# A change to a kernel

A Trainium2 kernel in Tile for eight cores. Each change is traced through the code before it is run; then its result is given, and at the end why.

## The kernel

This version passes the check below.

~~~python
import numpy as np
import ml_dtypes
from concourse import mybir
BF = mybir.dt.bfloat16
F32 = mybir.dt.float32
U32 = mybir.dt.uint32
ACT = mybir.ActivationFunctionType
ALU = mybir.AluOpType
AX = mybir.AxisListType
EPS = 1e-5
GRP = [list(range(8))]
NEG = -1e30
def input_shard_spec():
    c8 = ("core_a", "core_b", "hbm")
    return {
        "x": (c8, None, None, None),
        "L0_ffn_W1": (c8, None, None),
        "L0_ffn_b1": (c8, None),
        "L0_ffn_W2": (c8, None, None),
        "L0_ffn_b2": (c8, None),
    }
CL = {}
def _consts():
    parts = []
    off = 0
    def add(name, a):
        nonlocal off
        full = np.zeros((128, a.shape[1]), np.float32)
        full[: a.shape[0]] = a
        CL[name] = (off, a.shape[1])
        off += a.shape[1]
        parts.append(full)
    add("I", np.eye(128))
    t = np.arange(72)
    n = t % 36
    b = t // 36
    p = np.arange(128)
    d = p % 16
    inv = 1.0 / 10000.0 ** (np.arange(0, 16, 2, dtype=np.float64) / 16)
    ang = n[None, :] * inv[d % 8][:, None]
    add("cos", np.cos(ang))
    add("sin", np.sin(ang) * np.where(d < 8, -1.0, 1.0)[:, None])
    hm = np.zeros((128, 8, 72))
    for h in range(8):
        hm[h * 16 : h * 16 + 16, h] = 1
    add("hm", hm.reshape(128, 576))
    k36 = np.arange(36)
    add("mS", np.where(k36[None, :] <= n[:, None], 0.0, NEG))
    add("mT", np.where((b[:, None] == b[None, :]) & (n[:, None] <= n[None, :]), 0.0, NEG))
    ip = np.zeros((72, 128))
    ip[t, b * 64 + n] = 1
    add("ip", ip)
    d36 = np.zeros((128, 36))
    bs = np.zeros((128, 2, 72))
    for bb in range(2):
        d36[bb * 64 + k36, k36] = -1
        bs[bb * 64 : bb * 64 + 64, bb] = 1
    add("d36", d36)
    add("bs", bs.reshape(128, 144))
    add("io8", np.tile(np.arange(8), (128, 1)))
    add("one", np.ones((128, 128)))
    return np.concatenate(parts, axis=1).astype(ml_dtypes.bfloat16)
def kernel(tc, ins, outs):
    nc = tc.nc
    V, G, A, T, SY = nc.vector, nc.gpsimd, nc.scalar, nc.tensor, nc.sync
    out = outs[0]
    cdat = _consts()
    cdram = nc.inline_tensor(cdat, name="cst")
    from contextlib import ExitStack
    with ExitStack() as es:
        wp = es.enter_context(tc.tile_pool(name="wp", bufs=1))
        every = wp.tile([128, 8, 144], BF, name="every")
        zall = wp.tile([128, 8, 144], BF, name="zall")
        oall = wp.tile([72, 8, 256], BF, name="oall")
        cc = es.enter_context(
            tc.collective(replica_groups=GRP, shared_outs=[every[:], zall[:], oall[:]], sems=3)
        )
        s1, s2, s3 = cc.sems
        xr = wp.tile([96, 6, 96], BF, name="xr")
        wt = wp.tile([96, 8, 256], BF, name="wt")
        cst = wp.tile([128, cdat.shape[1]], BF, name="cst_sb")
        wq = wp.tile([128, 2, 768], BF, name="wq")
        wo = wp.tile([128, 2, 256], BF, name="wo")
        w1 = wp.tile([128, 2, 1024], BF, name="w1")
        w2 = wp.tile([128, 8, 256], BF, name="w2")
        e1 = wp.tile([128, 2, 1024], BF, name="e1")
        e2 = wp.tile([128, 8, 256], BF, name="e2")
        wr = wp.tile([128, 2, 8], BF, name="wr")
        RN = {}
        off = 0
        for nm, ln in (("ln1_g", 256), ("ln1_b", 256), ("bqkv", 768), ("bo", 256), ("ln2_g", 256),
                       ("ln2_b", 256), ("b1", 1024), ("b2", 256), ("eb1", 1024), ("eb2", 256), ("br", 8)):
            RN[nm] = (off, ln)
            off += ln
        rows = {nm: wp.tile([1, ln], BF, name="row_" + nm) for nm, (o, ln) in RN.items()}
        def row(nm, a=0, n=None):
            return rows[nm][0:1, a : a + (n or RN[nm][1])]
        def ld(eng, dst, src):
            eng.dma_start(out=dst, in_=src)
        xv = ins["x"].rearrange("b c (g p) w -> b c p g w", p=16)
        for b_ in range(2):
            for c_ in range(3):
                r0 = (b_ * 3 + c_) * 16
                (SY if c_ % 2 == 0 else A).dma_start(out=xr[r0 : r0 + 16], in_=xv[b_, c_])
        ld(A, wt[:], ins["L0_tok_W"].rearrange("(i q) h -> q i h", q=96))
        ld(SY, cst[:], cdram[:, :])
        def lr(eng, nm, key):
            src = ins[key]
            ap = src[0:1, :] if len(src.shape) == 2 else src[:].unsqueeze(0)
            ld(eng, rows[nm][:], ap)
        ld(A, wq[:], ins["L0_attn_Wqkv"].rearrange("(k p) n -> p k n", p=128))
        lr(SY, "ln1_g", "L0_attn_ln1_g")
        lr(SY, "ln1_b", "L0_attn_ln1_b")
        lr(A, "bqkv", "L0_attn_bqkv")
        ld(SY, wo[:], ins["L0_attn_Wo"].rearrange("(k p) n -> p k n", p=128))
        lr(A, "bo", "L0_attn_bo")
        lr(SY, "ln2_g", "L0_attn_ln2_g")
        lr(A, "ln2_b", "L0_attn_ln2_b")
        ld(SY, w1[:], ins["L0_attn_W1"].rearrange("(k p) n -> p k n", p=128))
        lr(A, "b1", "L0_attn_b1")
        ld(A, w2[:], ins["L0_attn_W2"].rearrange("(k p) n -> p k n", p=128))
        lr(SY, "b2", "L0_attn_b2")
        lr(SY, "eb1", "L0_ffn_b1")
        lr(SY, "eb2", "L0_ffn_b2")
        lr(SY, "br", "L0_ffn_br")
        ld(SY, wr[:], ins["L0_ffn_Wr"].rearrange("(k p) n -> p k n", p=128))
        ld(SY, e1[:], ins["L0_ffn_W1"][0].rearrange("(k p) n -> p k n", p=128))
        ld(SY, e2[:], ins["L0_ffn_W2"][0].rearrange("(k p) n -> p k n", p=128))
        def C(nm, p=128):
            o, w = CL[nm]
            return cst[0:p, o : o + w]
        sp = es.enter_context(tc.tile_pool(name="sp", bufs=1))
        mhalf = sp.tile([72, 1], F32, name="mhalf")
        G.memset(mhalf[:], -0.5)
        ebase = sp.tile([72, 8], F32, name="ebase")
        G.memset(ebase[:], float(np.e))
        psA = es.enter_context(ExitStack())
        pp = psA.enter_context(tc.psum_pool(name="pp", bufs=8))
        def ps(nm, shape, dt=F32):
            return pp.tile(shape, dt, name=nm, tag="ps")
        def lnorm(i, xin, o):
            st = sp.tile([72, 6], F32, name=f"st{i}")
            mv = sp.tile([72, 2], F32, name=f"mv{i}")
            ve = sp.tile([72, 1], F32, name=f"ve{i}")
            rs = sp.tile([72, 1], F32, name=f"rs{i}")
            V.bn_stats(out=st[:], in_=xin)
            V.bn_aggr(out=mv[:], in_=st[:])
            V.tensor_scalar(out=ve[:], in0=mv[:, 1:2], scalar1=EPS, scalar2=None, op0=ALU.add)
            G.tensor_tensor(out=rs[:], in0=ve[:], in1=mhalf[:], op=ALU.pow)
            V.tensor_scalar(out=o, in0=xin, scalar1=mv[:, 0:1], scalar2=rs[:], op0=ALU.subtract, op1=ALU.mult)
        def transpose2(i, src):
            pt = ps(f"pt{i}", [128, 2, 72], BF)
            for k in range(2):
                T.transpose(pt[:, k, :], src[:, k * 128 : k * 128 + 128], C("I", 72)[:, 0:72])
            return pt
        xp = sp.tile([96, 16, 36], BF, name="xp")
        xsrc = xr[:].rearrange("p g (x w) -> p w g x", w=16)
        xdst = xp[:].rearrange("p w (g x) -> p w g x", g=6)
        V.tensor_copy(out=xdst[:, 0:9], in_=xsrc[:, 0:9])
        A.activation(out=xdst[:, 9:16], in_=xsrc[:, 9:16], func=ACT.Copy)
        xpf = xp[:].rearrange("p w s -> p (w s)")
        S = sp.tile([96, 2, 288], BF, name="S")
        for hf in range(2):
            pt = ps(f"ptx{hf}", [96, 3, 96], BF)
            for j in range(3):
                c0 = j * 192 + hf * 96
                T.transpose(pt[:, j, :], xpf[:, c0 : c0 + 96], C("I", 96)[:, 0:96])
            dst = S[:, hf, :].rearrange("p (r j) -> p j r", j=3)
            if hf == 0:
                V.tensor_copy(out=dst, in_=pt[:])
            else:
                A.activation(out=dst, in_=pt[:], func=ACT.Copy)
        hps = ps("hps", [72, 256])
        for i in range(8):
            lhs = S[:, i % 2, :].rearrange("p (n i) -> p i n", i=4)[:, i // 2, :]
            T.matmul(hps[:], lhs, wt[:, i, :], start=(i == 0), stop=(i == 7))
        h = sp.tile([72, 256], F32, name="h")
        A.activation(out=h[:], in_=hps[:], func=ACT.Copy)
        cp1 = ps("cp1", [128, 4])
        cols1 = sp.tile([128, 4], F32, name="cols1")
        one11 = C("one", 1)[:, 0:1]
        for i, (nm, k) in enumerate((("ln1_g", 0), ("ln1_g", 1), ("ln1_b", 0), ("ln1_b", 1))):
            T.matmul(cp1[:, i : i + 1], row(nm, k * 128, 128), one11, start=True, stop=True)
        V.tensor_copy(out=cols1[:], in_=cp1[:])
        cp2 = ps("cp2", [128, 14])
        cols2 = sp.tile([128, 14], F32, name="cols2")
        lst = [("ln2_g", 0), ("ln2_g", 1), ("ln2_b", 0), ("ln2_b", 1)]
        lst += [("eb1", k) for k in range(8)] + [("eb2", 0), ("eb2", 1)]
        for i, (nm, k) in enumerate(lst):
            T.matmul(cp2[:, i : i + 1], row(nm, k * 128, 128), one11, start=True, stop=True)
        V.tensor_copy(out=cols2[:], in_=cp2[:])
        wsw = sp.tile([128, 2, 512], BF, name="wsw")
        bsw = sp.tile([1, 512], BF, name="bsw")
        sv = wq[:, :, 0:512].rearrange("p k (h x e) -> p k h x e", x=2, e=8)
        dv = wsw[:].rearrange("p k (h x e) -> p k h x e", x=2, e=8)
        for k in range(2):
            for x in range(2):
                G.tensor_copy(out=dv[:, k, :, x, :], in_=sv[:, k, :, 1 - x, :])
        bv = row("bqkv", 0, 512).rearrange("p (h x e) -> p h x e", x=2, e=8)
        bd = bsw[:].rearrange("p (h x e) -> p h x e", x=2, e=8)
        for x in range(2):
            G.tensor_copy(out=bd[:, :, x, :], in_=bv[:, :, 1 - x, :])
        n1 = sp.tile([72, 256], BF, name="n1")
        lnorm(1, hps[:], n1[:])
        pt1 = transpose2(1, n1)
        nT = sp.tile([128, 2, 72], BF, name="nT")
        V.tensor_scalar(out=nT[:, 0], in0=pt1[:, 0], scalar1=cols1[:, 0:1], scalar2=cols1[:, 2:3], op0=ALU.mult, op1=ALU.add)
        A.activation(out=nT[:, 1], in_=pt1[:, 1], func=ACT.Identity, scale=cols1[:, 1:2], bias=cols1[:, 3:4])
        one72 = C("one", 1)[:, 0:72]
        qk = ps("qk", [128, 4, 72])
        sw = ps("sw", [128, 4, 72])
        for c in range(4):
            for dst, w_, b_ in ((qk, wq, row("bqkv", c * 128, 128)), (sw, wsw, bsw[:, c * 128 : c * 128 + 128])):
                T.matmul(dst[:, c], b_, one72, start=True, stop=False)
                for k in range(2):
                    T.matmul(dst[:, c], w_[:, k, c * 128 : c * 128 + 128], nT[:, k], start=False, stop=(k == 1))
        vps = ps("vps", [72, 256])
        T.matmul(vps[:], one72, row("bqkv", 512, 256), start=True, stop=False)
        for k in range(2):
            T.matmul(vps[:], nT[:, k], wq[:, k, 512:768], start=False, stop=(k == 1))
        v17 = sp.tile([72, 16, 17], BF, name="v17")
        G.memset(v17[:], 1.0)
        A.activation(out=v17[:, :, 0:16], in_=vps[:].rearrange("p (h d) -> p h d", d=16), func=ACT.Copy)
        t1 = sp.tile([128, 4, 72], BF, name="t1")
        t2 = sp.tile([128, 4, 72], BF, name="t2")
        r = sp.tile([128, 4, 72], BF, name="r")
        cosb = C("cos").unsqueeze(1).to_broadcast([128, 4, 72])
        sinb = C("sin").unsqueeze(1).to_broadcast([128, 4, 72])
        V.tensor_tensor(out=t1[:], in0=qk[:], in1=cosb, op=ALU.mult)
        V.tensor_tensor(out=t2[:], in0=sw[:], in1=sinb, op=ALU.mult)
        V.tensor_tensor(out=r[:], in0=t1[:], in1=t2[:], op=ALU.add)
        qbf = sp.tile([128, 1216], BF, name="qbf")
        G.memset(qbf[:, 1152:1216], 0.0)
        qb = qbf[:, 0:1152].rearrange("p (c h t) -> p c h t", c=2, h=8)
        hm = C("hm").rearrange("p (h t) -> p h t", t=72)
        for c in range(2):
            V.tensor_tensor(out=qb[:, c], in0=r[:, c].unsqueeze(1).to_broadcast([128, 8, 72]), in1=hm, op=ALU.mult)
        m = sp.tile([128, 16], BF, name="m")
        md = sp.tile([128, 16, 36], BF, name="md")
        for c in range(2):
            sc = ps(f"sc{c}", [128, 8, 36])
            T.matmul(sc[:], C("ip", 72), C("mS", 72).unsqueeze(1).to_broadcast([72, 8, 36]), start=True, stop=False,
                     skip_group_check=True)
            for hh in range(8):
                for b in range(2):
                    q0 = (c * 8 + hh) * 72 + b * 36
                    T.matmul(sc[b * 64 : b * 64 + 64, hh, :], qbf[:, q0 : q0 + 64],
                             r[:, 2 + c, b * 36 : b * 36 + 36], start=False, stop=True, skip_group_check=True)
            V.tensor_reduce(out=m[:, c * 8 : c * 8 + 8], in_=sc[:], axis=AX.X, op=ALU.max)
            V.tensor_tensor(out=md[:, c * 8 : c * 8 + 8], in0=m[:, c * 8 : c * 8 + 8].unsqueeze(2).to_broadcast([128, 8, 36]),
                            in1=C("d36").unsqueeze(1).to_broadcast([128, 8, 36]), op=ALU.mult)
        pT = sp.tile([72, 16, 72], BF, name="pT")
        bs = C("bs").rearrange("p (b t) -> p b t", b=2)
        for g in range(4):
            sT = ps(f"sT{g}", [72, 2, 4, 36])
            T.matmul(sT[:], C("I", 72)[:, 0:72], C("mT", 72).rearrange("p (b q) -> p b q", b=2).unsqueeze(2).to_broadcast([72, 2, 4, 36]),
                     start=True, stop=False, skip_group_check=True)
            T.matmul(sT[:], r[:, 2 + g // 2, :],
                     qb[:, g // 2, (g % 2) * 4 : (g % 2) * 4 + 4, :].rearrange("p h (b q) -> p b h q", b=2),
                     start=False, stop=False, skip_group_check=True)
            for b in range(2):
                T.matmul(sT[:, b], bs[:, b, :], md[:, g * 4 : g * 4 + 4, :], start=False, stop=True, skip_group_check=True)
            A.activation(out=pT[:, g * 4 : g * 4 + 4].rearrange("p h (b q) -> p b h q", b=2), in_=sT[:], func=ACT.Exp, scale=0.25)
        ops_ = ps("ops", [72, 16, 17])
        for hh in range(16):
            T.matmul(ops_[:, hh, :], pT[:, hh, :], v17[:, hh, :], start=True, stop=True)
        rz = sp.tile([72, 16], F32, name="rz")
        V.reciprocal(out=rz[:], in_=ops_[:, :, 16])
        on = sp.tile([72, 256], BF, name="on")
        V.tensor_tensor(out=on[:].rearrange("p (h d) -> p h d", d=16), in0=ops_[:, :, 0:16],
                        in1=rz[:].unsqueeze(2).to_broadcast([72, 16, 16]), op=ALU.mult)
        pto = transpose2(2, on)
        oT = sp.tile([128, 2, 72], BF, name="oT")
        V.tensor_copy(out=oT[:, 0], in_=pto[:, 0])
        A.activation(out=oT[:, 1], in_=pto[:, 1], func=ACT.Copy)
        xps = ps("xps", [72, 256])
        T.matmul(xps[:], one72, row("bo"), start=True, stop=False)
        for k in range(2):
            T.matmul(xps[:], oT[:, k], wo[:, k, :], start=False, stop=(k == 1))
        x1 = sp.tile([72, 256], F32, name="x1")
        V.tensor_tensor(out=x1[:], in0=xps[:], in1=h[:], op=ALU.add)
        xh = sp.tile([72, 256], F32, name="xh")
        G.tensor_tensor(out=xh[:], in0=x1[:], in1=h[:], op=ALU.add)
        n2 = sp.tile([72, 256], BF, name="n2")
        lnorm(2, x1[:], n2[:])
        pt2 = transpose2(3, n2)
        mT = sp.tile([128, 2, 72], BF, name="mT")
        V.tensor_scalar(out=mT[:, 0], in0=pt2[:, 0], scalar1=cols2[:, 0:1], scalar2=cols2[:, 2:3], op0=ALU.mult, op1=ALU.add)
        A.activation(out=mT[:, 1], in_=pt2[:, 1], func=ACT.Identity, scale=cols2[:, 1:2], bias=cols2[:, 3:4])
        gT = sp.tile([128, 8, 72], BF, name="gT")
        for g in range(2):
            gp = ps(f"gp{g}", [128, 4, 72])
            for f in range(4):
                fo = (g * 4 + f) * 128
                T.matmul(gp[:, f], row("b1", fo, 128), one72, start=True, stop=False)
                for k in range(2):
                    T.matmul(gp[:, f], w1[:, k, fo : fo + 128], mT[:, k], start=False, stop=(k == 1))
            A.activation(out=gT[:, g * 4 : g * 4 + 4], in_=gp[:], func=ACT.Gelu)
        yps = ps("yps", [72, 256])
        T.matmul(yps[:], one72, row("b2"), start=True, stop=False)
        for f in range(8):
            T.matmul(yps[:], gT[:, f], w2[:, f, :], start=False, stop=(f == 7))
        x3 = sp.tile([72, 256], F32, name="x3")
        V.tensor_tensor(out=x3[:], in0=yps[:], in1=xh[:], op=ALU.add)
        y = sp.tile([72, 256], F32, name="y")
        yb = sp.tile([72, 256], BF, name="yb")
        st = sp.tile([72, 6], F32, name="st3")
        mv = sp.tile([72, 2], F32, name="mv3")
        ve = sp.tile([72, 1], F32, name="ve3")
        rs = sp.tile([72, 1], F32, name="rs3")
        V.bn_stats(out=st[:], in_=x3[:])
        V.bn_aggr(out=mv[:], in_=st[:])
        V.tensor_scalar(out=ve[:], in0=mv[:, 1:2], scalar1=EPS, scalar2=None, op0=ALU.add)
        G.tensor_tensor(out=rs[:], in0=ve[:], in1=mhalf[:], op=ALU.pow)
        V.tensor_scalar(out=yb[:], in0=x3[:], scalar1=mv[:, 0:1], scalar2=rs[:], op0=ALU.subtract, op1=ALU.mult)
        pt3 = transpose2(4, yb)
        yT = sp.tile([128, 2, 72], BF, name="yT")
        V.tensor_copy(out=yT[:, 0], in_=pt3[:, 0])
        A.activation(out=yT[:, 1], in_=pt3[:, 1], func=ACT.Copy)
        i1 = cc.remote_dma_broadcast_einops(every[:], yT[:].rearrange("p k t -> p (k t)"), remote_sem=s1, repeat="R p f -> S p R f")
        cc.wait_inc(s1, i1, acquire=[every[:]])
        V.tensor_scalar(out=y[:], in0=x3[:], scalar1=mv[:, 0:1], scalar2=rs[:], op0=ALU.subtract, op1=ALU.mult)
        lps = ps("lps", [72, 8])
        T.matmul(lps[:], one72, row("br"), start=True, stop=False)
        for k in range(2):
            T.matmul(lps[:], yT[:, k], wr[:, k, :], start=False, stop=(k == 1))
        lg = sp.tile([72, 8], F32, name="lg")
        V.tensor_copy(out=lg[:], in_=lps[:])
        mx = sp.tile([72, 8], F32, name="mx")
        ix = sp.tile([72, 8], U32, name="ix")
        V.max(out=mx[:], in_=lg[:])
        V.max_index(out=ix[:], in_max=mx[:], in_values=lg[:])
        ixf = sp.tile([72, 1], F32, name="ixf")
        V.tensor_copy(out=ixf[:], in_=ix[:, 0:1])
        oh = sp.tile([72, 8], F32, name="oh")
        V.tensor_scalar(out=oh[:], in0=C("io8", 72), scalar1=ixf[:], scalar2=None, op0=ALU.is_equal)
        ld_ = sp.tile([72, 8], F32, name="ld_")
        V.tensor_scalar(out=ld_[:], in0=lg[:], scalar1=mx[:, 0:1], scalar2=None, op0=ALU.subtract)
        ex = sp.tile([72, 8], F32, name="ex")
        G.tensor_tensor(out=ex[:], in0=ebase[:], in1=ld_[:], op=ALU.pow)
        es_ = sp.tile([72, 1], F32, name="es_")
        V.tensor_reduce(out=es_[:], in_=ex[:], axis=AX.X, op=ALU.add)
        gt = sp.tile([72, 1], F32, name="gt")
        V.reciprocal(out=gt[:], in_=es_[:])
        gm = sp.tile([72, 8], F32, name="gm")
        V.tensor_scalar(out=gm[:], in0=oh[:], scalar1=gt[:], scalar2=None, op0=ALU.mult)
        dg = sp.tile([72, 8, 72], BF, name="dg")
        V.tensor_tensor(out=dg[:], in0=C("I", 72)[:, 0:72].unsqueeze(1).to_broadcast([72, 8, 72]),
                        in1=gm[:].unsqueeze(2).to_broadcast([72, 8, 72]), op=ALU.mult)
        gb = sp.tile([128, 8, 72], BF, name="gb")
        for g in range(2):
            gbp = ps(f"gbp{g}", [128, 4, 72])
            T.matmul(gbp[:], C("one", 72), dg[:, g * 4 : g * 4 + 4, :], start=True, stop=True)
            V.tensor_copy(out=gb[:, g * 4 : g * 4 + 4], in_=gbp[:])
        psA.close()
        with tc.psum_pool(name="pz", bufs=1) as pz, tc.psum_pool(name="ph", bufs=2) as ph:
            zp = [[pz.tile([128, 4, 72], F32, name=f"zp{d}{n}") for n in range(2)] for d in range(2)]
            ev = every[:].rearrange("p r (k t) -> p r k t", k=2)
            gE = [None] * 8
            def w2mm(f):
                for n in range(2):
                    for d in range(2):
                        T.matmul(zp[d][n][:], e2[:, f, d * 128 : d * 128 + 128], gE[f][:, n], start=(f == 0), stop=(f == 7))
            for f in range(8):
                hp = ph.tile([128, 2, 512], F32, name="hp")
                for k in range(2):
                    for n in range(2):
                        T.matmul(hp[:, n, 0:288], e1[:, k, f * 128 : f * 128 + 128], ev[:, 4 * n : 4 * n + 4, k, :],
                                 start=(k == 0), stop=(k == 1))
                gE[f] = sp.tile([128, 2, 288], BF, name=f"gE{f}")
                A.activation(out=gE[f][:], in_=hp[:, :, 0:288], func=ACT.Gelu, bias=cols2[:, 4 + f : 5 + f])
                if f > 0:
                    w2mm(f - 1)
            w2mm(7)
            zT = sp.tile([128, 8, 2, 72], BF, name="zT")
            for n in range(2):
                for d in range(2):
                    dst = zT[:, 4 * n : 4 * n + 4, d, :]
                    if d == 0:
                        V.tensor_scalar(out=dst, in0=zp[d][n][:], scalar1=cols2[:, 12 + d : 13 + d], scalar2=None, op0=ALU.add)
                    else:
                        A.activation(out=dst, in_=zp[d][n][:], func=ACT.Identity, bias=cols2[:, 12 + d : 13 + d])
            i2 = cc.remote_dma_broadcast_einops(zall[:], zT[:].rearrange("p c k t -> p c (k t)"), remote_sem=s2,
                                                rearrange="R p S f -> S p R f")
            cc.wait_inc(s2, i2, acquire=[zall[:]])
        with tc.psum_pool(name="pf", bufs=1) as pf:
            zg = sp.tile([128, 8, 2, 72], BF, name="zg")
            zv = zall[:].rearrange("p r (k t) -> p r k t", k=2)
            for k in range(2):
                V.tensor_tensor(out=zg[:, :, k, :], in0=zv[:, :, k, :], in1=gb[:], op=ALU.mult)
            fps = pf.tile([72, 256], F32, name="fps")
            for k in range(2):
                for e in range(8):
                    T.matmul(fps[:, k * 128 : k * 128 + 128], zg[:, e, k, :], C("I"), start=(e == 0), stop=(e == 7))
            x4 = sp.tile([72, 256], F32, name="x4")
            V.tensor_tensor(out=x4[:], in0=fps[:], in1=y[:], op=ALU.add)
            ob = sp.tile([72, 256], BF, name="ob")
            lnorm(4, x4[:], ob[:])
            i3 = cc.remote_dma_broadcast_einops(oall[:], ob[:], remote_sem=s3, repeat="R p f -> S p R f")
            cc.wait_inc(s3, i3, acquire=[oall[:]])
            SY.dma_start(out=out.rearrange("b n d -> (b n) d").rearrange("(r t) d -> t r d", t=72), in_=oall[:])
~~~

## The check

Each version is built for the chip and then run in the instruction-level simulator with its race detector on. The run must end, and the outputs must be finite and agree with the reference within bounds. A version can fail by a data race, a semaphore race, a deadlock, NaN or inf, wrong values, a read of memory that it has not written, or a refusal by the build. The simulator fills memory that was never written with NaN and refuses most reads of bytes that still belong to an earlier tile. Tile gives a tile its slot at its first write; tiles of one tag take their slots in the order in which the code first writes them, while other ready work may be reordered; a deadlock over slots is found when the kernel is built.

## Change 1, to the kernel above

~~~diff
--- before.py
+++ after.py
@@ -67,7 +67,9 @@
     cdat = _consts()
     cdram = nc.inline_tensor(cdat, name="cst")
     from contextlib import ExitStack
+    ET = mybir.EngineType
     with ExitStack() as es:
+        es.enter_context(tc.manual_schedule(engines={ET.PE, ET.Activation, ET.DVE}))
         wp = es.enter_context(tc.tile_pool(name="wp", bufs=1))
         every = wp.tile([128, 8, 144], BF, name="every")
         zall = wp.tile([128, 8, 144], BF, name="zall")
@@ -86,67 +88,66 @@
         e1 = wp.tile([128, 2, 1024], BF, name="e1")
         e2 = wp.tile([128, 8, 256], BF, name="e2")
         wr = wp.tile([128, 2, 8], BF, name="wr")
-        RN = {}
-        off = 0
-        for nm, ln in (("ln1_g", 256), ("ln1_b", 256), ("bqkv", 768), ("bo", 256), ("ln2_g", 256),
-                       ("ln2_b", 256), ("b1", 1024), ("b2", 256), ("eb1", 1024), ("eb2", 256), ("br", 8)):
-            RN[nm] = (off, ln)
-            off += ln
-        rows = {nm: wp.tile([1, ln], BF, name="row_" + nm) for nm, (o, ln) in RN.items()}
-        def row(nm, a=0, n=None):
-            return rows[nm][0:1, a : a + (n or RN[nm][1])]
+        rwa_ = wp.tile([128, 384], F32, name="rwa")
+        rwb_ = wp.tile([128, 512], F32, name="rwb")
+        V.memset(rwa_[:], 0.0)
+        G.memset(rwb_[:], 0.0)
+        rwa, rwb = rwa_[:].bitcast(BF), rwb_[:].bitcast(BF)
+        RA = {"L0_attn_ln1_g": 0, "L0_attn_ln1_b": 1, "L0_attn_bqkv": 2}
+        RB = {"L0_attn_bo": 0, "L0_attn_ln2_g": 1, "L0_attn_ln2_b": 2, "L0_attn_b1": 3, "L0_attn_b2": 4,
+              "L0_ffn_b1": 5, "L0_ffn_b2": 6, "L0_ffn_br": 7}
+        def C(nm, p=128):
+            o, w = CL[nm]
+            return cst[0:p, o : o + w]
+        def sel(i, n):
+            return C("I")[:, i : i + 1].to_broadcast([128, n])
         def ld(eng, dst, src):
             eng.dma_start(out=dst, in_=src)
-        xv = ins["x"].rearrange("b c (g p) w -> b c p g w", p=16)
+        def lr(eng, rw, i, key):
+            src = ins[key]
+            n = src.shape[-1]
+            ld(eng, rw[i : i + 1, 0:n], src[0:1, :] if len(src.shape) == 2 else src[:].unsqueeze(0))
+        sp = es.enter_context(tc.tile_pool(name="sp", bufs=1))
+        ebase = sp.tile([72, 8], F32, name="ebase")
+        epst = sp.tile([72, 1], F32, name="epst")
+        G.memset(epst[:], EPS)
+        G.memset(ebase[:], float(np.e))
+        v17 = sp.tile([72, 16, 17], BF, name="v17")
+        G.memset(v17[:], 1.0)
+        qbf = sp.tile([128, 1216], BF, name="qbf")
+        G.memset(qbf[:, 1152:1216], 0.0)
+        A.preload_act_table_set("natural_log_exp_and_others")
         for b_ in range(2):
-            for c_ in range(3):
-                r0 = (b_ * 3 + c_) * 16
-                (SY if c_ % 2 == 0 else A).dma_start(out=xr[r0 : r0 + 16], in_=xv[b_, c_])
+            ld(SY, xr[b_ * 48 : b_ * 48 + 48], ins["x"][b_].rearrange("c (g p) w -> c p g w", p=16))
         ld(A, wt[:], ins["L0_tok_W"].rearrange("(i q) h -> q i h", q=96))
         ld(SY, cst[:], cdram[:, :])
-        def lr(eng, nm, key):
-            src = ins[key]
-            ap = src[0:1, :] if len(src.shape) == 2 else src[:].unsqueeze(0)
-            ld(eng, rows[nm][:], ap)
-        ld(A, wq[:], ins["L0_attn_Wqkv"].rearrange("(k p) n -> p k n", p=128))
-        lr(SY, "ln1_g", "L0_attn_ln1_g")
-        lr(SY, "ln1_b", "L0_attn_ln1_b")
-        lr(A, "bqkv", "L0_attn_bqkv")
+        ld(SY, wq[:], ins["L0_attn_Wqkv"].rearrange("(k p) n -> p k n", p=128))
+        for k_, i_ in RA.items():
+            lr(G, rwa, i_, k_)
+        for k_, i_ in RB.items():
+            lr(G, rwb, i_, k_)
         ld(SY, wo[:], ins["L0_attn_Wo"].rearrange("(k p) n -> p k n", p=128))
-        lr(A, "bo", "L0_attn_bo")
-        lr(SY, "ln2_g", "L0_attn_ln2_g")
-        lr(A, "ln2_b", "L0_attn_ln2_b")
         ld(SY, w1[:], ins["L0_attn_W1"].rearrange("(k p) n -> p k n", p=128))
-        lr(A, "b1", "L0_attn_b1")
-        ld(A, w2[:], ins["L0_attn_W2"].rearrange("(k p) n -> p k n", p=128))
-        lr(SY, "b2", "L0_attn_b2")
-        lr(SY, "eb1", "L0_ffn_b1")
-        lr(SY, "eb2", "L0_ffn_b2")
-        lr(SY, "br", "L0_ffn_br")
+        ld(SY, w2[:], ins["L0_attn_W2"].rearrange("(k p) n -> p k n", p=128))
         ld(SY, wr[:], ins["L0_ffn_Wr"].rearrange("(k p) n -> p k n", p=128))
         ld(SY, e1[:], ins["L0_ffn_W1"][0].rearrange("(k p) n -> p k n", p=128))
         ld(SY, e2[:], ins["L0_ffn_W2"][0].rearrange("(k p) n -> p k n", p=128))
-        def C(nm, p=128):
-            o, w = CL[nm]
-            return cst[0:p, o : o + w]
-        sp = es.enter_context(tc.tile_pool(name="sp", bufs=1))
-        mhalf = sp.tile([72, 1], F32, name="mhalf")
-        G.memset(mhalf[:], -0.5)
-        ebase = sp.tile([72, 8], F32, name="ebase")
-        G.memset(ebase[:], float(np.e))
-        psA = es.enter_context(ExitStack())
-        pp = psA.enter_context(tc.psum_pool(name="pp", bufs=8))
+        ph1 = es.enter_context(ExitStack())
+        px = ph1.enter_context(tc.psum_pool(name="px", bufs=1))
+        pp = ph1.enter_context(tc.psum_pool(name="pp", bufs=6))
         def ps(nm, shape, dt=F32):
             return pp.tile(shape, dt, name=nm, tag="ps")
-        def lnorm(i, xin, o):
+        def lnorm(i, xin, o, table=None):
             st = sp.tile([72, 6], F32, name=f"st{i}")
             mv = sp.tile([72, 2], F32, name=f"mv{i}")
             ve = sp.tile([72, 1], F32, name=f"ve{i}")
             rs = sp.tile([72, 1], F32, name=f"rs{i}")
             V.bn_stats(out=st[:], in_=xin)
             V.bn_aggr(out=mv[:], in_=st[:])
-            V.tensor_scalar(out=ve[:], in0=mv[:, 1:2], scalar1=EPS, scalar2=None, op0=ALU.add)
-            G.tensor_tensor(out=rs[:], in0=ve[:], in1=mhalf[:], op=ALU.pow)
+            A.activation(out=ve[:], in_=mv[:, 1:2], func=ACT.Ln, bias=epst[:])
+            A.activation(out=rs[:], in_=ve[:], func=ACT.Exp, scale=-0.5)
+            if table:
+                A.preload_act_table_set(table)
             V.tensor_scalar(out=o, in0=xin, scalar1=mv[:, 0:1], scalar2=rs[:], op0=ALU.subtract, op1=ALU.mult)
         def transpose2(i, src):
             pt = ps(f"pt{i}", [128, 2, 72], BF)
@@ -160,6 +161,7 @@
         A.activation(out=xdst[:, 9:16], in_=xsrc[:, 9:16], func=ACT.Copy)
         xpf = xp[:].rearrange("p w s -> p (w s)")
         S = sp.tile([96, 2, 288], BF, name="S")
+        S2 = sp.tile([96, 2, 288], BF, name="S2")
         for hf in range(2):
             pt = ps(f"ptx{hf}", [96, 3, 96], BF)
             for j in range(3):
@@ -170,57 +172,43 @@
                 V.tensor_copy(out=dst, in_=pt[:])
             else:
                 A.activation(out=dst, in_=pt[:], func=ACT.Copy)
-        hps = ps("hps", [72, 256])
-        for i in range(8):
-            lhs = S[:, i % 2, :].rearrange("p (n i) -> p i n", i=4)[:, i // 2, :]
-            T.matmul(hps[:], lhs, wt[:, i, :], start=(i == 0), stop=(i == 7))
-        h = sp.tile([72, 256], F32, name="h")
-        A.activation(out=h[:], in_=hps[:], func=ACT.Copy)
+        X1 = px.tile([72, 256], F32, name="X1")
+        X3 = px.tile([72, 256], F32, name="X3")
+        def embed(dst, src, stop):
+            for i in (0, 2, 4, 6, 1, 3, 5, 7):
+                lhs = src[:, i % 2, :].rearrange("p (n i) -> p i n", i=4)[:, i // 2, :]
+                T.matmul(dst[:], lhs, wt[:, i, :], start=(i == 0), stop=(stop and i == 7), skip_group_check=True)
+        embed(X1, S, True)
+        G.tensor_scalar(out=S2[:], in0=S[:], scalar1=2.0, scalar2=0.0, op0=ALU.mult, op1=ALU.add)
         cp1 = ps("cp1", [128, 4])
         cols1 = sp.tile([128, 4], F32, name="cols1")
-        one11 = C("one", 1)[:, 0:1]
-        for i, (nm, k) in enumerate((("ln1_g", 0), ("ln1_g", 1), ("ln1_b", 0), ("ln1_b", 1))):
-            T.matmul(cp1[:, i : i + 1], row(nm, k * 128, 128), one11, start=True, stop=True)
+        for i in range(2):
+            for k in range(2):
+                T.matmul(cp1[:, 2 * i + k : 2 * i + k + 1], rwa[:, k * 128 : k * 128 + 128], sel(i, 1), start=True, stop=True)
+        n1 = sp.tile([72, 256], BF, name="n1")
+        lnorm(1, X1[:], n1[:])
         V.tensor_copy(out=cols1[:], in_=cp1[:])
-        cp2 = ps("cp2", [128, 14])
-        cols2 = sp.tile([128, 14], F32, name="cols2")
-        lst = [("ln2_g", 0), ("ln2_g", 1), ("ln2_b", 0), ("ln2_b", 1)]
-        lst += [("eb1", k) for k in range(8)] + [("eb2", 0), ("eb2", 1)]
-        for i, (nm, k) in enumerate(lst):
-            T.matmul(cp2[:, i : i + 1], row(nm, k * 128, 128), one11, start=True, stop=True)
-        V.tensor_copy(out=cols2[:], in_=cp2[:])
-        wsw = sp.tile([128, 2, 512], BF, name="wsw")
-        bsw = sp.tile([1, 512], BF, name="bsw")
-        sv = wq[:, :, 0:512].rearrange("p k (h x e) -> p k h x e", x=2, e=8)
-        dv = wsw[:].rearrange("p k (h x e) -> p k h x e", x=2, e=8)
-        for k in range(2):
-            for x in range(2):
-                G.tensor_copy(out=dv[:, k, :, x, :], in_=sv[:, k, :, 1 - x, :])
-        bv = row("bqkv", 0, 512).rearrange("p (h x e) -> p h x e", x=2, e=8)
-        bd = bsw[:].rearrange("p (h x e) -> p h x e", x=2, e=8)
-        for x in range(2):
-            G.tensor_copy(out=bd[:, :, x, :], in_=bv[:, :, 1 - x, :])
-        n1 = sp.tile([72, 256], BF, name="n1")
-        lnorm(1, hps[:], n1[:])
+        embed(X3, S2, False)
         pt1 = transpose2(1, n1)
         nT = sp.tile([128, 2, 72], BF, name="nT")
         V.tensor_scalar(out=nT[:, 0], in0=pt1[:, 0], scalar1=cols1[:, 0:1], scalar2=cols1[:, 2:3], op0=ALU.mult, op1=ALU.add)
         A.activation(out=nT[:, 1], in_=pt1[:, 1], func=ACT.Identity, scale=cols1[:, 1:2], bias=cols1[:, 3:4])
-        one72 = C("one", 1)[:, 0:72]
         qk = ps("qk", [128, 4, 72])
         sw = ps("sw", [128, 4, 72])
-        for c in range(4):
-            for dst, w_, b_ in ((qk, wq, row("bqkv", c * 128, 128)), (sw, wsw, bsw[:, c * 128 : c * 128 + 128])):
-                T.matmul(dst[:, c], b_, one72, start=True, stop=False)
+        for dst, swap in ((qk, False), (sw, True)):
+            for c in range(4):
+                def wcol(a):
+                    a = a[:, c * 128 : c * 128 + 128]
+                    if swap:
+                        a = a.rearrange("p (h x e) -> p h x e", x=2, e=8)[:, :, ::-1, :]
+                    return a
+                T.matmul(dst[:, c], wcol(rwa), sel(2, 72), start=True, stop=False)
                 for k in range(2):
-                    T.matmul(dst[:, c], w_[:, k, c * 128 : c * 128 + 128], nT[:, k], start=False, stop=(k == 1))
+                    T.matmul(dst[:, c], wcol(wq[:, k]), nT[:, k], start=False, stop=(k == 1))
         vps = ps("vps", [72, 256])
-        T.matmul(vps[:], one72, row("bqkv", 512, 256), start=True, stop=False)
+        T.matmul(vps[:], sel(2, 72), rwa[:, 512:768], start=True, stop=False)
         for k in range(2):
             T.matmul(vps[:], nT[:, k], wq[:, k, 512:768], start=False, stop=(k == 1))
-        v17 = sp.tile([72, 16, 17], BF, name="v17")
-        G.memset(v17[:], 1.0)
-        A.activation(out=v17[:, :, 0:16], in_=vps[:].rearrange("p (h d) -> p h d", d=16), func=ACT.Copy)
         t1 = sp.tile([128, 4, 72], BF, name="t1")
         t2 = sp.tile([128, 4, 72], BF, name="t2")
         r = sp.tile([128, 4, 72], BF, name="r")
@@ -229,38 +217,51 @@
         V.tensor_tensor(out=t1[:], in0=qk[:], in1=cosb, op=ALU.mult)
         V.tensor_tensor(out=t2[:], in0=sw[:], in1=sinb, op=ALU.mult)
         V.tensor_tensor(out=r[:], in0=t1[:], in1=t2[:], op=ALU.add)
-        qbf = sp.tile([128, 1216], BF, name="qbf")
-        G.memset(qbf[:, 1152:1216], 0.0)
+        A.activation(out=v17[:, :, 0:16], in_=vps[:].rearrange("p (h d) -> p h d", d=16), func=ACT.Copy)
         qb = qbf[:, 0:1152].rearrange("p (c h t) -> p c h t", c=2, h=8)
         hm = C("hm").rearrange("p (h t) -> p h t", t=72)
         for c in range(2):
             V.tensor_tensor(out=qb[:, c], in0=r[:, c].unsqueeze(1).to_broadcast([128, 8, 72]), in1=hm, op=ALU.mult)
         m = sp.tile([128, 16], BF, name="m")
         md = sp.tile([128, 16, 36], BF, name="md")
+        scs = []
         for c in range(2):
             sc = ps(f"sc{c}", [128, 8, 36])
+            scs.append(sc)
             T.matmul(sc[:], C("ip", 72), C("mS", 72).unsqueeze(1).to_broadcast([72, 8, 36]), start=True, stop=False,
                      skip_group_check=True)
+        for c in range(2):
+            sc = scs[c]
             for hh in range(8):
                 for b in range(2):
                     q0 = (c * 8 + hh) * 72 + b * 36
                     T.matmul(sc[b * 64 : b * 64 + 64, hh, :], qbf[:, q0 : q0 + 64],
                              r[:, 2 + c, b * 36 : b * 36 + 36], start=False, stop=True, skip_group_check=True)
             V.tensor_reduce(out=m[:, c * 8 : c * 8 + 8], in_=sc[:], axis=AX.X, op=ALU.max)
+        for c in range(2):
             V.tensor_tensor(out=md[:, c * 8 : c * 8 + 8], in0=m[:, c * 8 : c * 8 + 8].unsqueeze(2).to_broadcast([128, 8, 36]),
                             in1=C("d36").unsqueeze(1).to_broadcast([128, 8, 36]), op=ALU.mult)
         pT = sp.tile([72, 16, 72], BF, name="pT")
         bs = C("bs").rearrange("p (b t) -> p b t", b=2)
+        sTs = []
         for g in range(4):
             sT = ps(f"sT{g}", [72, 2, 4, 36])
+            sTs.append(sT)
             T.matmul(sT[:], C("I", 72)[:, 0:72], C("mT", 72).rearrange("p (b q) -> p b q", b=2).unsqueeze(2).to_broadcast([72, 2, 4, 36]),
                      start=True, stop=False, skip_group_check=True)
             T.matmul(sT[:], r[:, 2 + g // 2, :],
                      qb[:, g // 2, (g % 2) * 4 : (g % 2) * 4 + 4, :].rearrange("p h (b q) -> p b h q", b=2),
                      start=False, stop=False, skip_group_check=True)
+        for g in range(4):
             for b in range(2):
-                T.matmul(sT[:, b], bs[:, b, :], md[:, g * 4 : g * 4 + 4, :], start=False, stop=True, skip_group_check=True)
-            A.activation(out=pT[:, g * 4 : g * 4 + 4].rearrange("p h (b q) -> p b h q", b=2), in_=sT[:], func=ACT.Exp, scale=0.25)
+                T.matmul(sTs[g][:, b], bs[:, b, :], md[:, g * 4 : g * 4 + 4, :], start=False, stop=True, skip_group_check=True)
+            A.activation(out=pT[:, g * 4 : g * 4 + 4].rearrange("p h (b q) -> p b h q", b=2), in_=sTs[g][:], func=ACT.Exp, scale=0.25)
+        cp2 = ps("cp2", [128, 14])
+        cols2 = sp.tile([128, 14], F32, name="cols2")
+        lst = [(1, 0), (1, 1), (2, 0), (2, 1)] + [(5, k) for k in range(8)] + [(6, 0), (6, 1)]
+        for i, (ri, k) in enumerate(lst):
+            T.matmul(cp2[:, i : i + 1], rwb[:, k * 128 : k * 128 + 128], sel(ri, 1), start=True, stop=True)
+        V.tensor_copy(out=cols2[:], in_=cp2[:])
         ops_ = ps("ops", [72, 16, 17])
         for hh in range(16):
             T.matmul(ops_[:, hh, :], pT[:, hh, :], v17[:, hh, :], start=True, stop=True)
@@ -269,108 +270,99 @@
         on = sp.tile([72, 256], BF, name="on")
         V.tensor_tensor(out=on[:].rearrange("p (h d) -> p h d", d=16), in0=ops_[:, :, 0:16],
                         in1=rz[:].unsqueeze(2).to_broadcast([72, 16, 16]), op=ALU.mult)
+        for X in (X1, X3):
+            T.matmul(X[:], sel(0, 72), rwb[:, 0:256], start=False, stop=False, skip_group_check=True)
+        T.matmul(X3[:], sel(4, 72), rwb[:, 0:256], start=False, stop=False, skip_group_check=True)
         pto = transpose2(2, on)
         oT = sp.tile([128, 2, 72], BF, name="oT")
         V.tensor_copy(out=oT[:, 0], in_=pto[:, 0])
         A.activation(out=oT[:, 1], in_=pto[:, 1], func=ACT.Copy)
-        xps = ps("xps", [72, 256])
-        T.matmul(xps[:], one72, row("bo"), start=True, stop=False)
         for k in range(2):
-            T.matmul(xps[:], oT[:, k], wo[:, k, :], start=False, stop=(k == 1))
-        x1 = sp.tile([72, 256], F32, name="x1")
-        V.tensor_tensor(out=x1[:], in0=xps[:], in1=h[:], op=ALU.add)
-        xh = sp.tile([72, 256], F32, name="xh")
-        G.tensor_tensor(out=xh[:], in0=x1[:], in1=h[:], op=ALU.add)
+            T.matmul(X1[:], oT[:, k], wo[:, k, :], start=False, stop=(k == 1), skip_group_check=True)
+        for k in range(2):
+            T.matmul(X3[:], oT[:, k], wo[:, k, :], start=False, stop=False, skip_group_check=True)
         n2 = sp.tile([72, 256], BF, name="n2")
-        lnorm(2, x1[:], n2[:])
+        lnorm(2, X1[:], n2[:], "gelu_and_others")
+        gps = [ps(f"gp{g}", [128, 4, 72]) for g in range(2)]
         pt2 = transpose2(3, n2)
         mT = sp.tile([128, 2, 72], BF, name="mT")
         V.tensor_scalar(out=mT[:, 0], in0=pt2[:, 0], scalar1=cols2[:, 0:1], scalar2=cols2[:, 2:3], op0=ALU.mult, op1=ALU.add)
         A.activation(out=mT[:, 1], in_=pt2[:, 1], func=ACT.Identity, scale=cols2[:, 1:2], bias=cols2[:, 3:4])
         gT = sp.tile([128, 8, 72], BF, name="gT")
         for g in range(2):
-            gp = ps(f"gp{g}", [128, 4, 72])
+            gp = gps[g]
             for f in range(4):
                 fo = (g * 4 + f) * 128
-                T.matmul(gp[:, f], row("b1", fo, 128), one72, start=True, stop=False)
+                T.matmul(gp[:, f], rwb[:, fo : fo + 128], sel(3, 72), start=True, stop=False)
                 for k in range(2):
                     T.matmul(gp[:, f], w1[:, k, fo : fo + 128], mT[:, k], start=False, stop=(k == 1))
             A.activation(out=gT[:, g * 4 : g * 4 + 4], in_=gp[:], func=ACT.Gelu)
-        yps = ps("yps", [72, 256])
-        T.matmul(yps[:], one72, row("b2"), start=True, stop=False)
+        A.preload_act_table_set("natural_log_exp_and_others")
         for f in range(8):
-            T.matmul(yps[:], gT[:, f], w2[:, f, :], start=False, stop=(f == 7))
-        x3 = sp.tile([72, 256], F32, name="x3")
-        V.tensor_tensor(out=x3[:], in0=yps[:], in1=xh[:], op=ALU.add)
-        y = sp.tile([72, 256], F32, name="y")
+            T.matmul(X3[:], gT[:, f], w2[:, f, :], start=False, stop=(f == 7), skip_group_check=True)
         yb = sp.tile([72, 256], BF, name="yb")
-        st = sp.tile([72, 6], F32, name="st3")
-        mv = sp.tile([72, 2], F32, name="mv3")
-        ve = sp.tile([72, 1], F32, name="ve3")
-        rs = sp.tile([72, 1], F32, name="rs3")
-        V.bn_stats(out=st[:], in_=x3[:])
-        V.bn_aggr(out=mv[:], in_=st[:])
-        V.tensor_scalar(out=ve[:], in0=mv[:, 1:2], scalar1=EPS, scalar2=None, op0=ALU.add)
-        G.tensor_tensor(out=rs[:], in0=ve[:], in1=mhalf[:], op=ALU.pow)
-        V.tensor_scalar(out=yb[:], in0=x3[:], scalar1=mv[:, 0:1], scalar2=rs[:], op0=ALU.subtract, op1=ALU.mult)
+        lnorm(3, X3[:], yb[:], "gelu_and_others")
         pt3 = transpose2(4, yb)
         yT = sp.tile([128, 2, 72], BF, name="yT")
         V.tensor_copy(out=yT[:, 0], in_=pt3[:, 0])
         A.activation(out=yT[:, 1], in_=pt3[:, 1], func=ACT.Copy)
         i1 = cc.remote_dma_broadcast_einops(every[:], yT[:].rearrange("p k t -> p (k t)"), remote_sem=s1, repeat="R p f -> S p R f")
         cc.wait_inc(s1, i1, acquire=[every[:]])
-        V.tensor_scalar(out=y[:], in0=x3[:], scalar1=mv[:, 0:1], scalar2=rs[:], op0=ALU.subtract, op1=ALU.mult)
-        lps = ps("lps", [72, 8])
-        T.matmul(lps[:], one72, row("br"), start=True, stop=False)
-        for k in range(2):
-            T.matmul(lps[:], yT[:, k], wr[:, k, :], start=False, stop=(k == 1))
-        lg = sp.tile([72, 8], F32, name="lg")
-        V.tensor_copy(out=lg[:], in_=lps[:])
-        mx = sp.tile([72, 8], F32, name="mx")
-        ix = sp.tile([72, 8], U32, name="ix")
-        V.max(out=mx[:], in_=lg[:])
-        V.max_index(out=ix[:], in_max=mx[:], in_values=lg[:])
-        ixf = sp.tile([72, 1], F32, name="ixf")
-        V.tensor_copy(out=ixf[:], in_=ix[:, 0:1])
-        oh = sp.tile([72, 8], F32, name="oh")
-        V.tensor_scalar(out=oh[:], in0=C("io8", 72), scalar1=ixf[:], scalar2=None, op0=ALU.is_equal)
-        ld_ = sp.tile([72, 8], F32, name="ld_")
-        V.tensor_scalar(out=ld_[:], in0=lg[:], scalar1=mx[:, 0:1], scalar2=None, op0=ALU.subtract)
-        ex = sp.tile([72, 8], F32, name="ex")
-        G.tensor_tensor(out=ex[:], in0=ebase[:], in1=ld_[:], op=ALU.pow)
-        es_ = sp.tile([72, 1], F32, name="es_")
-        V.tensor_reduce(out=es_[:], in_=ex[:], axis=AX.X, op=ALU.add)
-        gt = sp.tile([72, 1], F32, name="gt")
-        V.reciprocal(out=gt[:], in_=es_[:])
-        gm = sp.tile([72, 8], F32, name="gm")
-        V.tensor_scalar(out=gm[:], in0=oh[:], scalar1=gt[:], scalar2=None, op0=ALU.mult)
-        dg = sp.tile([72, 8, 72], BF, name="dg")
-        V.tensor_tensor(out=dg[:], in0=C("I", 72)[:, 0:72].unsqueeze(1).to_broadcast([72, 8, 72]),
-                        in1=gm[:].unsqueeze(2).to_broadcast([72, 8, 72]), op=ALU.mult)
-        gb = sp.tile([128, 8, 72], BF, name="gb")
-        for g in range(2):
-            gbp = ps(f"gbp{g}", [128, 4, 72])
-            T.matmul(gbp[:], C("one", 72), dg[:, g * 4 : g * 4 + 4, :], start=True, stop=True)
-            V.tensor_copy(out=gb[:, g * 4 : g * 4 + 4], in_=gbp[:])
-        psA.close()
-        with tc.psum_pool(name="pz", bufs=1) as pz, tc.psum_pool(name="ph", bufs=2) as ph:
+        ph1.close()
+        with ExitStack() as q2:
+            pz = q2.enter_context(tc.psum_pool(name="pz", bufs=1, reuse_waits="tile"))
             zp = [[pz.tile([128, 4, 72], F32, name=f"zp{d}{n}") for n in range(2)] for d in range(2)]
+            ph = q2.enter_context(tc.psum_pool(name="ph", bufs=3, reuse_waits="tile"))
+            pr = q2.enter_context(tc.psum_pool(name="pr", bufs=1, reuse_waits="tile"))
+            lps = pr.tile([72, 8], F32, name="lps", tag="r")
+            T.matmul(lps[:], sel(7, 72), rwb[:, 0:8], start=True, stop=False)
+            for k in range(2):
+                T.matmul(lps[:], yT[:, k], wr[:, k, :], start=False, stop=(k == 1))
+            lg = sp.tile([72, 8], F32, name="lg")
+            V.tensor_copy(out=lg[:], in_=lps[:])
+            mx = sp.tile([72, 8], F32, name="mx")
+            ix = sp.tile([72, 8], U32, name="ix")
+            V.max(out=mx[:], in_=lg[:])
+            ld_ = sp.tile([72, 8], F32, name="ld_")
+            V.tensor_scalar(out=ld_[:], in0=lg[:], scalar1=mx[:, 0:1], scalar2=None, op0=ALU.subtract)
+            ex = sp.tile([72, 8], F32, name="ex")
+            G.tensor_tensor(out=ex[:], in0=ebase[:], in1=ld_[:], op=ALU.pow)
+            V.max_index(out=ix[:], in_max=mx[:], in_values=lg[:])
+            ixf = sp.tile([72, 1], F32, name="ixf")
+            V.tensor_copy(out=ixf[:], in_=ix[:, 0:1])
+            oh = sp.tile([72, 8], F32, name="oh")
+            V.tensor_scalar(out=oh[:], in0=C("io8", 72), scalar1=ixf[:], scalar2=None, op0=ALU.is_equal)
+            es_ = sp.tile([72, 1], F32, name="es_")
+            V.tensor_reduce(out=es_[:], in_=ex[:], axis=AX.X, op=ALU.add)
+            gt = sp.tile([72, 1], F32, name="gt")
+            V.reciprocal(out=gt[:], in_=es_[:])
+            gm = sp.tile([72, 8], F32, name="gm")
+            V.tensor_scalar(out=gm[:], in0=oh[:], scalar1=gt[:], scalar2=None, op0=ALU.mult)
+            dg = sp.tile([72, 8, 72], BF, name="dg")
+            V.tensor_tensor(out=dg[:], in0=C("I", 72)[:, 0:72].unsqueeze(1).to_broadcast([72, 8, 72]),
+                            in1=gm[:].unsqueeze(2).to_broadcast([72, 8, 72]), op=ALU.mult)
+            gb = sp.tile([128, 8, 72], BF, name="gb")
             ev = every[:].rearrange("p r (k t) -> p r k t", k=2)
-            gE = [None] * 8
+            gE = {}
             def w2mm(f):
                 for n in range(2):
                     for d in range(2):
-                        T.matmul(zp[d][n][:], e2[:, f, d * 128 : d * 128 + 128], gE[f][:, n], start=(f == 0), stop=(f == 7))
+                        T.matmul(zp[d][n][:], e2[:, f, d * 128 : d * 128 + 128], gE[f, n][:], start=(f == 0), stop=(f == 7))
             for f in range(8):
-                hp = ph.tile([128, 2, 512], F32, name="hp")
-                for k in range(2):
-                    for n in range(2):
-                        T.matmul(hp[:, n, 0:288], e1[:, k, f * 128 : f * 128 + 128], ev[:, 4 * n : 4 * n + 4, k, :],
+                hp = [ph.tile([128, 4, 72], F32, name="hp") for n in range(2)]
+                for n in range(2):
+                    for k in range(2):
+                        T.matmul(hp[n][:], e1[:, k, f * 128 : f * 128 + 128], ev[:, 4 * n : 4 * n + 4, k, :],
                                  start=(k == 0), stop=(k == 1))
-                gE[f] = sp.tile([128, 2, 288], BF, name=f"gE{f}")
-                A.activation(out=gE[f][:], in_=hp[:, :, 0:288], func=ACT.Gelu, bias=cols2[:, 4 + f : 5 + f])
+                    gE[f, n] = sp.tile([128, 4, 72], BF, name=f"gE{f}{n}")
+                    A.activation(out=gE[f, n][:], in_=hp[n][:], func=ACT.Gelu, bias=cols2[:, 4 + f : 5 + f])
                 if f > 0:
                     w2mm(f - 1)
+                if f in (4, 5):
+                    g = f - 4
+                    gbp = pr.tile([128, 4, 72], F32, name=f"gbp{g}", tag="r")
+                    T.matmul(gbp[:], C("one", 72), dg[:, g * 4 : g * 4 + 4, :], start=True, stop=True)
+                    V.tensor_copy(out=gb[:, g * 4 : g * 4 + 4], in_=gbp[:])
             w2mm(7)
             zT = sp.tile([128, 8, 2, 72], BF, name="zT")
             for n in range(2):
@@ -380,22 +372,22 @@
                         V.tensor_scalar(out=dst, in0=zp[d][n][:], scalar1=cols2[:, 12 + d : 13 + d], scalar2=None, op0=ALU.add)
                     else:
                         A.activation(out=dst, in_=zp[d][n][:], func=ACT.Identity, bias=cols2[:, 12 + d : 13 + d])
+            A.preload_act_table_set("natural_log_exp_and_others")
             i2 = cc.remote_dma_broadcast_einops(zall[:], zT[:].rearrange("p c k t -> p c (k t)"), remote_sem=s2,
                                                 rearrange="R p S f -> S p R f")
             cc.wait_inc(s2, i2, acquire=[zall[:]])
-        with tc.psum_pool(name="pf", bufs=1) as pf:
+        with tc.psum_pool(name="pf", bufs=1, reuse_waits="tile") as pf:
+            fps = pf.tile([72, 256], F32, name="fps")
             zg = sp.tile([128, 8, 2, 72], BF, name="zg")
             zv = zall[:].rearrange("p r (k t) -> p r k t", k=2)
+            T.matmul(fps[:], C("I", 72)[:, 0:72], yb[:], start=True, stop=False, skip_group_check=True)
             for k in range(2):
                 V.tensor_tensor(out=zg[:, :, k, :], in0=zv[:, :, k, :], in1=gb[:], op=ALU.mult)
-            fps = pf.tile([72, 256], F32, name="fps")
-            for k in range(2):
                 for e in range(8):
-                    T.matmul(fps[:, k * 128 : k * 128 + 128], zg[:, e, k, :], C("I"), start=(e == 0), stop=(e == 7))
-            x4 = sp.tile([72, 256], F32, name="x4")
-            V.tensor_tensor(out=x4[:], in0=fps[:], in1=y[:], op=ALU.add)
+                    T.matmul(fps[:, k * 128 : k * 128 + 128], zg[:, e, k, :], C("I"), start=False, stop=(e == 7),
+                             skip_group_check=True)
             ob = sp.tile([72, 256], BF, name="ob")
-            lnorm(4, x4[:], ob[:])
+            lnorm(4, fps[:], ob[:])
             i3 = cc.remote_dma_broadcast_einops(oall[:], ob[:], remote_sem=s3, repeat="R p f -> S p R f")
             cc.wait_inc(s3, i3, acquire=[oall[:]])
             SY.dma_start(out=out.rearrange("b n d -> (b n) d").rearrange("(r t) d -> t r d", t=72), in_=oall[:])
~~~

### Trace

1. The hunks in order.
- `tc.manual_schedule(engines={ET.PE, ET.Activation, ET.DVE})` fixes the order of three engines.
- `rows` become `rwa_` and `rwb_`, F32 tiles zeroed and viewed as bf16, with one parameter per partition; `sel` picks a row.
- - The memsets of `v17`, `qbf` and `ebase` move up, `epst` is new, and `mhalf` goes.
- The x load becomes two DMAs; the row loads issue from GpSimd.
- PSUM becomes `px` (X1, X3) plus `pp` with 6 slots.
- `lnorm` uses Ln and Exp with table preloads.
- `h`, `xps`, `x1`, `xh`, `yps`, `x3` fold into X1 and X3, with `S2` as the doubled patches.
- `wsw` and `bsw` become reversed access patterns.
- The sc and sT loops are split, and `cp2` moves later.
- Phase two uses `pz`, `ph` (3), `pr` (1) with `reuse_waits="tile"`; routing moves there.
- `fps` is seeded with `yb`, replacing `y`.

2. Row tiles. `rwa_` is [128, 384] F32, so 768 bf16 columns, and `bqkv` has 768. `rwb_` gives 1024, and `b1` and `eb1` have 1024. The whole tiles are zeroed before the row DMAs land in the same tile, and Tile orders overlapping writes. Does a one-hot contraction over 128 partitions meet unwritten bytes? No: `V.memset(rwa_[:], 0.0)` and `G.memset(rwb_[:], 0.0)` cover every partition, so 0 times 0 is added.

3. Row numbers. `cp1` columns 2i+k hold g0, g1, b0, b1, as `cols1[:, 0:1]` with `cols1[:, 2:3]` expects. `cp2` takes rows 1, 2, 5, 6, which `RB` names ln2_g, ln2_b, ffn_b1, ffn_b2; columns 4 to 11 are eb1 and 12 to 13 eb2. Later `sel(0)` is bo, `sel(4)` b2, `sel(3)` b1, `sel(7)` br, and `sel(2)` on `rwa` bqkv. All match.

4. The x load. The destination is 48 partitions by 6 by 96; the source view is [3, 16, 6, 96]. Partition b*48 + c*16 + p receives (c, p), equal to the old `r0`. The counts agree at 27648 elements. Whether the builder accepts the unequal ranks is decided outside the printed lines, so it supports no finding.

5. Swapped weights. `rearrange("p (h x e) -> p h x e", x=2, e=8)[:, :, ::-1, :]` gives 8 by 2 by 8 with steps 16, -8, 1, that is 128 columns. The old code wrote `sv[:, k, :, 1 - x, :]` into x, the same permutation, and both weight and bias pass through `wcol`. Is such a stationary operand legal? It keeps dim 0 on partitions and has three free dims, which the four-dimensional operand form described in the Trainium skill's SBUF page holds; the partition rule there is kept.

6. X1 as a long-lived accumulator. `embed` runs i = 0, 2, 4, 6, 1, 3, 5, 7 with start only at 0 and stop at 7. LayerNorm 1 reads X1, then bo and two Wo products arrive with start=False. Does the earlier stop spoil the accumulation? The Trainium skill's PSUM page says `last_mm` has no observable effect and the bits remain until a further first matmul in that bank. Each of X1 and X3 owns a bank in `px`, so no other start clears them. The later matmuls write after the `n1` read, which Tile tracks as a dependency.

7. X3's arithmetic. It sums 2h, bo, b2, Wo products and eight W2 products. The old `x3 = yps + (x1 + h)` with `x1 = xps + h` is the same sum. `S2` is an exact doubling in bf16, apart from overflow. GpSimd reads SBUF `S` and writes SBUF, so it touches no PSUM.

8. Slots in phase one: 2 + 6 = 8 banks. First writes run ptx0, ptx1, cp1, pt1, qk, sw, then vps.
- vps needs ptx0, released by a copy that precedes it.
- sc0 needs ptx1; sc1 needs cp1, copied to `cols1`.
- sT0 to sT3 need pt1, qk, sw, vps. The readers are the nT pair, t1, t2 and the `v17` copy.
- Could the split sT loop wait on something behind it on the fixed PE order? The `v17` copy comes before the first of the four sT Exps on Activation and needs only vps and the early memset of `v17`, so it does not wait on sT.
- cp2 and ops take sc0 and sc1, freed by the two max reductions, which need only earlier PE work.
- pt2 takes sT0; pt3 is written before gp0 although `gps` is created earlier. These three and gp1 need sT0 to sT3 and all four Exps are past. No cycle.

9. Ordered engines against `lnorm`. DVE runs bn_stats, bn_aggr; Activation runs Ln, Exp; DVE then scales. For LayerNorm 1 the `cols1` copy follows `n1` on DVE, and its cp1 matmuls precede `transpose2(1, n1)` on PE. The PE `embed(X3, S2, False)` waits only on GpSimd. This closes without a cycle.

10. Activation tables. Ln and Exp run under `natural_log_exp_and_others`, which the ScalarE page gives both; Copy is filler in every set, and Identity needs none of the expensive anchors. `gelu_and_others` is requested after the second and third rsqrt, and the log set returns after each Gelu group. Program order on Activation keeps these in place.

11. Phase two: 4 + 3 + 1 = 8 banks. The `hp` tiles rotate: f=0 takes slots 0, 1; f=1 takes 2, then 0 after Gelu(0, 0); f=7 is the fifteenth and sixteenth, slots 2 and 0. Each Gelu needs only matmuls already issued. `lps`, `gbp0`, `gbp1` share one slot; `lg` frees the first, and the `gb` copies the next. The pow on GpSimd feeds `dg`, and `gbp0` sits before `w2mm(7)`. Could GpSimd meet the s2 wait before that pow? That wait follows `i2`, which depends on `zT`, which depends on PE work behind `dg`; the scheduler cannot hold it ready earlier.

12. The last pool. `T.matmul(fps[:], C("I", 72)[:, 0:72], yb[:], start=True...)` covers all 256 columns, setting the bits; sixteen products with start=False then add onto 128-column halves. `yb` is the bf16 form of the old `y`, so the residual changes by a bf16 rounding, about the rounding of `ob`. The value error is small.

13. Pool handover. `ph1.close()` precedes the new pools, whose `reuse_waits="tile"` narrows waits to overlaid tiles. X3's last reader, the `yb` scale, has already gone before its overlay is written, subject to those waits. The implementation is not printed; nothing shown drops a wait. Removed names (`row`, `one72`, `mhalf`, `wsw`, `y`) have no remaining use. SBUF shrinks.

14. Weighing. No certain fault was found. The riskiest new accesses are the resumed accumulations in X1 and X3, closed by the one embed start at `start=(i == 0)` in a private bank, and the fixed order over six slots, closed by step 8. The remaining doubt lies in builder acceptance of the uneven x DMA and the reversed slice. The forecast is a pass.

Verdict before the run: it passes the check (chance of passing: 77 in 100).

### Result

The version was refused by the build.

~~~text
AssertionError: matmul: the stationary operand (lhsT) lowers to [[768, 128], [16, 8], [-8, 2], [1, 8]], which must be a [K, M] pattern with exactly one free dimension (got 4 dims including the partition dim); slice or rearrange lhsT so its free dims merge (the compiler back end: "RHS AP can only have one free dimension")
~~~

## Trying a fix

The message says that a stationary operand may have one free dimension, but one lowers to three: [16, 8], [-8, 2], [1, 8] behind the partition pair [768, 128]. The row of 768 bf16 elements is `rwa`, so this is the swapped bias `wcol(rwa)`. `[:, :, ::-1, :]` reverses the halves of each 16-column head; the steps 16, -8, 1 cannot merge. `wcol(wq[:, k])` makes the same three free dims from a 1536-element row and would be refused next. Step 5 applied a general operand form where the stationary one is narrower. One repair is to give contiguous 128-column slices with the halves already exchanged. Permuting the output instead would cross partitions, so both sources are copied swapped into one SBUF tile, keeping the one-hot bias. Other printed stationary slices have one free dim.

~~~diff
--- before.py
+++ after.py
@@ -196,14 +196,17 @@
         qk = ps("qk", [128, 4, 72])
         sw = ps("sw", [128, 4, 72])
-        for dst, swap in ((qk, False), (sw, True)):
+        wsw = sp.tile([128, 3, 512], BF, name="wsw")
+        plain = (wq[:, 0, 0:512], wq[:, 1, 0:512], rwa[:, 0:512])
+        for k in range(3):
+            sv = plain[k].rearrange("p (h x e) -> p h x e", x=2, e=8)
+            dv = wsw[:, k, :].rearrange("p (h x e) -> p h x e", x=2, e=8)
+            for x in range(2):
+                G.tensor_copy(out=dv[:, :, x, :], in_=sv[:, :, 1 - x, :])
+        swapped = (wsw[:, 0, :], wsw[:, 1, :], wsw[:, 2, :])
+        for dst, ws in ((qk, plain), (sw, swapped)):
             for c in range(4):
-                def wcol(a):
-                    a = a[:, c * 128 : c * 128 + 128]
-                    if swap:
-                        a = a.rearrange("p (h x e) -> p h x e", x=2, e=8)[:, :, ::-1, :]
-                    return a
-                T.matmul(dst[:, c], wcol(rwa), sel(2, 72), start=True, stop=False)
+                T.matmul(dst[:, c], ws[2][:, c * 128 : c * 128 + 128], sel(2, 72), start=True, stop=False)
                 for k in range(2):
-                    T.matmul(dst[:, c], wcol(wq[:, k]), nT[:, k], start=False, stop=(k == 1))
+                    T.matmul(dst[:, c], ws[k][:, c * 128 : c * 128 + 128], nT[:, k], start=False, stop=(k == 1))
         vps = ps("vps", [72, 256])
         T.matmul(vps[:], sel(2, 72), rwa[:, 512:768], start=True, stop=False)
~~~

Every `qk` and `sw` stationary slice is now [1, 128] in its one free dim. The six copies read fully written tiles and add 3072 bytes per partition, and the fixed tensor order waits only on GpSimd work whose sources are loads and a memset, so no cycle arises. Building stopped halfway through the code, so the later pools, `reuse_waits="tile"` and the resumed X1 and X3 groups are still untried; that is the larger risk. Chance of passing: 77 in 100.

The patched version was refused by the build.

~~~text
ValueError: Unable to balance aps with more than 3 dims for APs xr_105 and x with shapes [48, 6, 1, 96] and [3, 16, 6, 96]; aps [[576, 48], [96, 6], [1, 1], [1, 96]] and [[9216, 3], [96, 16], [1536, 6], [1, 96]]
Generated at kernel.py:105
ant_traceback:   File "test.py", line 543, in test_kernel
_ret = kernel(tc, ins, outs)
File "kernel.py", line 121, in kernel
ld(SY, xr[b_ * 48 : b_ * 48 + 48], ins["x"][b_].rearrange("c (g p) w -> c p g w", p=16))
File "kernel.py", line 105, in ld
eng.dma_start(out=dst, in_=src)
I-131:  SP DMACopy out=[sym_ap(xr_105)] in=[sym_ap(x)] queue=qSPDynamicHW mode=Copy oob_is_err=True cce_op=AluOpType.bypass single_packet=False ant_dge_precooked=False  update:S[DMAHW0_88]+=16 layer=timed_kernel
~~~

### A second try, on top of the first

The first fault is gone: no stationary operand is refused, and a fault that it hid now shows. The two sides of an `x` load cannot be balanced within three dims. For `xr` the pairs are [576, 48], [96, 6], [1, 96]; the image view has [9216, 3], [96, 16], [1536, 6], [1, 96]. Partition c*16 + p steps 9216 with c and 96 with p. Sixteen steps of 96 make 1536, not 9216, so (c, p) cannot merge into 48, and g and w cannot merge either. Matching both sides needs four dims. The line merging three channels into one DMA set this off; step 4 left its acceptance open. A repair must drop one source dim: one DMA per channel keeps 16 partitions, six groups and 96 columns on both sides.

~~~diff
--- before.py
+++ after.py
@@ -119,5 +119,7 @@
         A.preload_act_table_set("natural_log_exp_and_others")
         for b_ in range(2):
-            ld(SY, xr[b_ * 48 : b_ * 48 + 48], ins["x"][b_].rearrange("c (g p) w -> c p g w", p=16))
+            for c_ in range(3):
+                r0 = (b_ * 3 + c_) * 16
+                ld(SY, xr[r0 : r0 + 16], ins["x"][b_, c_].rearrange("(g p) w -> p g w", p=16))
         ld(A, wt[:], ins["L0_tok_W"].rearrange("(i q) h -> q i h", q=96))
         ld(SY, cst[:], cdram[:, :])
~~~

Each load now has [16, 6, 96] on both sides, the shape that the passing kernel used, and the six loads fill all 96 partitions of `xr` once. The rest of the x path is untouched. The new risk is small; what remains is whatever the two refusals hid, above all the PSUM handover with `reuse_waits="tile"`, the fixed engine order and the bf16 residual. None shows a fault in the printed lines. Chance of passing: 80 in 100.

The patched version passed the check.

The pass bears out both causes: one free dim for each stationary slice, and an x load within three dims. No run tested the x hunk without the `wsw` hunk, and the patched version was not run on a chip. The patch cures both faults. It gives up the copy-free swap, bringing back six GpSimd copies, and the two-DMA x load. The six loads all issue from `SY`; they could alternate with `A` again.

## Why change 1 failed

Two build rules decide the case, each from a message. Outside the DoubleRow modes, a matmul's stationary operand must lower to partitions and exactly one free dim; the materialised `wsw` and `bsw` kept the kernel before the change within it. A DMA is refused when its two sides cannot be balanced within three dims; the earlier one-channel loads into 16 partitions of `xr` kept to that.

On a chip. The build refuses this version, so no program exists and nothing reaches a chip.

The trace in hindsight. Step 5 holds the error behind the first refusal. It derived the right steps, 16, -8 and 1, then took the room in an operand's general encoding as proof of legality. The builder allows the stationary operand of a matmul less than that form can hold.

The diff gave the warning: it deletes the GpSimd copies that filled `wsw` and `bsw` and puts the permutation into lhsT, while every stationary operand of the passing kernel has one free dim, even the stride-4 `lhs` of the `hps` loop.

Step 4 compared partitions and element counts, which agree, and then set acceptance aside as undecidable. The strides were printed in effect: c steps 9216 and p steps 96, so the source keeps four dims whatever the destination does. The first try's run reported exactly this load.

Step 14 named both the uneven x DMA and the reversed slice as the remaining doubt, yet forecast a pass at 77 in 100. Both were refused.

Step 11 also rests on a wrong picture, though its finding of no deadlock does not depend on it: it speaks of GpSimd meeting the s2 wait. As written, `cc.wait_inc(s2, i2, acquire=[zall[:]])` only declares that the count will come and holds no engine; this core's later accesses to `zall` wait for it.

Step 2 ends in a slip that does not change its finding: "0 times 0" is true only of partitions without a parameter. On the other parameter rows the selector's 0 meets a loaded value, which adds 0 as long as that value is finite.

To carry over. When a change moves a column permutation from a copy into a matmul's lhsT, write out the lowered free dims and merge them; outside the DoubleRow modes, the builder refuses a stationary operand that keeps more than one. Do the same for both sides of a DMA that joins several loads: count the dims that will not merge, not only the elements.
